# A change to a kernel

A Trainium2 kernel in Tile. Each change is traced through the code before it is run; then its result is given, and at the end why.

## The inputs

From the reference program:

~~~python
kernel_name = 'mk_adaln_attn_ffn_d1_seqx_r4_ac83b5'
~~~

The reference program's inputs, by name, type and shape:

~~~text
x: float32 [2, 1024, 256]
cond_8: float32 [2, 8]
L0_cond_W_base: float32 [256, 256]
L0_cond_b_base: float32 [256]
L0_cond_As: float32 [8, 16, 256]
L0_cond_Bs: float32 [8, 256, 16]
L0_attn_in_proj_w: float32 [1024, 256]
L0_attn_out_proj_w: float32 [256, 512]
L0_attn_conv_w_f: float32 [512, 4]
L0_attn_conv_b_f: float32 [512]
L0_attn_x_proj_w_f: float32 [48, 512]
L0_attn_dt_proj_w_f: float32 [512, 16]
L0_attn_dt_proj_b_f: float32 [512]
L0_attn_A_log_f: float32 [512, 16]
L0_attn_D_f: float32 [512]
L0_attn_conv_w_r: float32 [512, 4]
L0_attn_conv_b_r: float32 [512]
L0_attn_x_proj_w_r: float32 [48, 512]
L0_attn_dt_proj_w_r: float32 [512, 16]
L0_attn_dt_proj_b_r: float32 [512]
L0_attn_A_log_r: float32 [512, 16]
L0_attn_D_r: float32 [512]
L0_cond2_weight: float32 [8, 256, 256]
L0_cond2_mask: float32 [256, 256]
L0_cond2_bias: float32 [256]
L0_ffn_Wg: float32 [256, 8]
L0_ffn_bg: float32 [8]
L0_ffn_W1: float32 [8, 256, 1024]
L0_ffn_W2: float32 [8, 1024, 256]
L0_ffn_W3: float32 [8, 256, 1024]
~~~

## The kernel

This version passes the check below. Parts that the changes do not touch are left out, as marked.

~~~python
from contextlib import ExitStack
from functools import partial
import concourse.bass as bass
import concourse.tile as tile
from concourse import mybir
from concourse.bass import ds, ts
from concourse.masks import make_identity, make_upper_triangular
from concourse._compat import with_exitstack
F32 = mybir.dt.float32
BF16 = mybir.dt.bfloat16
I32 = mybir.dt.int32
AF = mybir.ActivationFunctionType
# ... lines 13 to 15 left out
P = 128
B, L, DM = 2, 1024, 256
NT = B * L
DI, NS, DTR, DC = 512, 16, 16, 4
NE, HF = 8, 1024
TC = 512
KD = DM // P
KI = DI // P
# ... lines 24 to 26 left out
QW = 32
NI = P // QW
NG = NS // NI
NQ = DI // QW
# ... lines 31 to 38 left out
WBUFS = 3
SURE_FULL, SURE_MIXED, STRIDE = 23, 3, 6
EXEC = list(range(FIRST))
for n in range(SURE_FULL):
    EXEC.append(FIRST + n)
    if n % STRIDE == STRIDE - 1:
        EXEC.append(FULL + n // STRIDE)
# ... lines 46 to 73 left out
):
    nc = tc.nc
    const = ctx.enter_context(tc.tile_pool(name="const", bufs=1))
    ident = const.tile([P, P], F32, name="ident")
    make_identity(nc, ident)
# ... lines 79 to 81 left out
    c2_bias_sb = const.tile([P, KD], F32, name="c2_bias_sb")
    moe_dram = ctx.enter_context(tc.tile_pool(name="moe_dram", bufs=1, space=bass.MemoryType.DRAM))
    yrows = moe_dram.tile([NT + P, DM], F32, name="yrows")
    xrows = moe_dram.tile([NT + P, DM], F32, name="xrows")
    xrows0 = moe_dram.tile([L, DM], F32, name="xrows0")
    in_eff = const.tile([P, B, KD, 2 * DI], F32, name="in_eff")
    xp = const.tile([P, KI, L + 2 * PADX], F32, name="xp")
    wg_sb = const.tile([P, KD, NE], F32, name="wg_sb")
    bg_sb = const.tile([P, NE], F32, name="bg_sb")
    logits = const.tile([P, NTT, NE], F32, name="logits")
    consumed = const.tile([P, NE], F32, name="consumed")
    eid = const.tile([P, WBUFS + FULL], F32, name="eid")
    ctl = const.tile([P, 2, FULL], I32, name="ctl")
    ctl_half = const.tile([P, NE], I32, name="ctl_half")
    used = const.tile([P, 1], I32, name="used")
    pair = ctx.enter_context(tc.tile_pool(name="pair", bufs=2))
    small = ctx.enter_context(tc.tile_pool(name="small", bufs=2))
    mamba = ExitStack()
    dram = mamba.enter_context(tc.tile_pool(name="dram", bufs=2, space=bass.MemoryType.DRAM))
    mconst = mamba.enter_context(tc.tile_pool(name="mconst", bufs=1))
    in_bias = mconst.tile([P, 2 * KI], F32, name="in_bias")
    out_projT_sb = mconst.tile([P, KI, DM], F32, name="out_projT_sb")
    fold = mconst.tile([P, QW], F32, name="fold")
    dirs = []
    for tag, (conv_w, conv_b, xprojT, dtprojT, dt_b, a_log, d_skip) in (("f", dir_f), ("r", dir_r)):
        dirs.append(
            dict(
                conv_w=mconst.tile([P, KI, DC], F32, name=f"conv_w_{tag}"),
                conv_b=mconst.tile([P, KI], F32, name=f"conv_b_{tag}"),
                xprojT=mconst.tile([P, KI, XROWS], F32, name=f"xprojT_{tag}"),
                dtprojT=mconst.tile([XROWS, DI], F32, name=f"dtprojT_{tag}"),
# ... lines 113 to 119 stand in the diff
        conv_w, conv_b, xprojT, dtprojT, dt_b, a_log, d_skip = (dir_f, dir_r)[rev]
        w = dirs[rev]
        eng.dma_start(w["conv_w"], conv_w.rearrange("(k p) c -> p k c", p=P))
        eng.dma_start(w["conv_b"], conv_b)
        eng.dma_start(w["xprojT"], xprojT.rearrange("(k p) m -> p k m", p=P))
        eng.dma_start(w["dtprojT"][ROW_DT : ROW_DT + DTR, :], dtprojT)
        eng.dma_start(w["dt_b"], dt_b)
        for i in range(NI):
            eng.dma_start(
                w["a"][ts(i, QW)], a_log[:, ts(i, NG)].rearrange("(g c) s -> c g s", c=QW)
            )
        eng.dma_start(w["d"], d_skip)
# ... lines 132 to 143 stand in the diff
            nc.gpsimd.tensor_scalar(
                cdiag[:, d, k, :], ident, dirs[rev]["conv_w"][:, d, k : k + 1], None, ALU.mult
            )
    def turn_diagonals(rev, d):
        for k in range(DC):
            tap = dirs[rev]["conv_w"][:, d, k : k + 1]
            nc.scalar.activation(cdiag[:, d, k, :], ident, AF.Identity, scale=tap)
    own = dict(reuse_waits="tile")
    ps_b = mamba.enter_context(tc.tile_pool(name="ps_b", bufs=1, space=PSUM, **own))
    ps_a = mamba.enter_context(tc.tile_pool(name="ps_a", bufs=2, space=PSUM, **own))
    ps_y = mamba.enter_context(tc.tile_pool(name="ps_y", bufs=1, space=PSUM, **own))
    ps_m = mamba.enter_context(tc.tile_pool(name="ps_m", bufs=1, space=PSUM, **own))
    banks_of = {"da": ps_a, "yp": ps_y, "mm": ps_m}
    first_banks = []
    def bank(name):
        tag = first_banks.pop(0) if first_banks else "mm"
        return banks_of[tag].tile([P, TC], F32, tag=tag, name=name)
    traced = nc.cur_bb.bb.instructions
    pinned = {}
    def pin(start):
        no_sync = mybir.DependencyInfo(
            mybir.DependencyClass.NoSync, mybir.DependencyReason.DATA
        )
        for ins in traced[start:]:
            if ins.engine in pinned:
                tc.add_manual_dep(ins, pinned[ins.engine], no_sync, reason="in order")
            pinned[ins.engine] = ins.name
    mark = len(traced)
    early = ExitStack()
    c2 = early.enter_context(tc.tile_pool(name="c2", bufs=1))
    fsb = early.enter_context(tc.tile_pool(name="fold_sb", bufs=1))
# ... lines 175 to 184 left out
    spread_w = fsb.tile([QW, NI, QW], F32, name="spread_w")
    in_projT_sb = pair.tile([P, KD, 2 * DI], F32, tag="sz", name="in_projT_sb")
# ... lines 187 to 218 left out
    sel = dirs[0]["dtprojT"][0:NS, :].rearrange("n (s i c) -> n s i c", s=NG, i=NI)
    nc.vector.tensor_copy(
        sel.rearrange("n s i c -> n i s c"),
        ident[0:NS, 0:NS]
        .rearrange("n (i s) -> n i s", s=NG)
        .unsqueeze(3)
        .to_broadcast([NS, NI, NG, QW]),
    )
    nc.vector.tensor_copy(spread_w, ident[0:QW, 0:QW].unsqueeze(1).to_broadcast([QW, NI, QW]))
    nc.vector.tensor_reduce(fold, ident.rearrange("p (i c) -> p c i", c=QW), AX.X, ALU.add)
    first_banks += ["yp"]
    as_ps = bank("as_ps")[:, 0:DM]
    for k in range(KD):
        nc.tensor.transpose(as_ps[:, ts(k, P)], asT_sb[:, k, :], ident)
    nc.vector.tensor_copy(as_sb, as_ps)
    def effective_product(b, m, pw):
        for k in range(KD):
# ... lines 236 to 239 left out
            nc.tensor.matmul(
                pw[:, cols], w_baseT_sb[:, k, ts(m, P)], ident, start=False, stop=True
# ... lines 242 to 251 left out
    def bias_product(n, pib):
        for m in range(KI):
# ... lines 254 to 262 left out
    def make_wbot(n):
        for b, g in [wbot.pop(0) for _ in range(n)]:
# ... lines 265 to 273 left out
    first_banks += ["da", "da", "mm", "yp", "da"]
# ... lines 275 to 278 left out
    for k in range(KD):
        pe = bank(f"pe_0_{k}_0")
        in_product(0, k, 0, pe)
        (nc.vector.tensor_copy, nc.scalar.copy)[k](in_eff[:, 0, k, 0:DI], pe)
    pib = bank("pib_0")[:, 0:KI]
    bias_product(0, pib)
    nc.vector.tensor_copy(in_bias[:, 0:KI], pib)
    ready_a(0)
    ready_d(0)
    AHEAD = 2
    order = []
    for b in range(B):
        order += [(b, 0, c) for c in range(NCH)] + [(b, 1, c) for c in reversed(range(NCH))]
    nblk = len(order)
    total = nblk * NQ
# ... lines 294 to 298 left out
    def step(product, act=(), hold=1, vector=(), pool=(), then=()):
        return dict(
            product=product,
            act=list(act),
            hold=hold,
# ... lines 304 to 308 left out
    def step_in(b, c, m):
        box = {}
        def product():
            box["ps"] = bank(f"px_{b}_{c}_{m}")
            project(box["ps"], b, m, ds(b * L + c * TC, TC))
        def evict():
            nc.scalar.activation(
                xp[:, m, ds(PADX + c * TC, TC)],
                box["ps"],
                AF.Identity,
                bias=in_bias[:, m : m + 1],
            )
        return step(product, [evict])
    szs = {}
    def step_gate(i, m):
        b, rev, c = order[i]
        box = {}
        def product():
            if m == 0:
                szs[i] = pair.tile([P, KI, TC], F32, tag="sz", name=f"sz_{i}")
            box["ps"] = bank(f"pz_{i}_{m}")
            project(box["ps"], b, KI + m, ds(b * L + c * TC, TC))
        def evict():
            nc.scalar.activation(
                szs[i][:, m, :], box["ps"], AF.Identity, bias=in_bias[:, KI + m : KI + m + 1]
            )
        return step(product, [evict])
    blocks = {}
    def steps_prepare(i, spares={}):
        b, rev, c = order[i]
        w = dirs[rev]
        nm = f"{b}_{rev}_{c}"
        blk = blocks[i] = {}
        blk["xc"] = xc = pair.tile([P, KI, TC], F32, tag="xc", name=f"xc_{nm}")
        out = []
        def conv(d):
            box = {}
            def product():
                box["ps"] = bank(f"pcv_{nm}_{d}")
                for k in range(DC):
                    off = c * TC + (2 * PADX - k if rev else k)
                    nc.tensor.matmul(
                        box["ps"],
                        cdiag[:, d, k, :],
                        xp[:, d, ds(off, TC)],
                        start=(k == 0),
                        stop=(k == DC - 1),
                    )
            def evict():
                nc.scalar.activation(
# ... lines 359 to 377 stand in the diff
            box = {}
            def product():
                box["ps"] = bank(f"pd_{nm}")
                ks = FIRST_TURN if i == 0 else range(KI)
                for k in ks:
                    nc.tensor.matmul(
                        box["ps"][0:XROWS, :],
                        w["xprojT"][:, k, :],
                        xc[:, k, :],
                        start=(k == ks[0]),
                        stop=(k == ks[-1]),
                    )
            def evict():
                blk["xdbl"] = small.tile([XROWS, TC], F32, tag="xdbl", name=f"xdbl_{nm}")
                nc.scalar.copy(blk["xdbl"], box["ps"][0:XROWS, :])
            def write_c():
                blk["crow"] = dram.tile([NI, NG * TC], F32, tag="crow", name=f"crow_{nm}")
                nc.sync.dma_start(
                    blk["crow"].rearrange("i (s t) -> (i s) t", s=NG),
                    blk["xdbl"][ROW_C : ROW_C + NS, :],
                )
            def read_c(k):
                assert ("hb", i) not in taken
                if k == 0:
                    blk["c4"] = pair.tile([P, NG, TC], F32, tag="c4", name=f"c4_{nm}")
                nc.sync.dma_start(
                    blk["c4"][ts(k, QW)].rearrange("c s t -> c (s t)"),
                    blk["crow"][k : k + 1, :].to_broadcast([QW, NG * TC]),
                )
            reads = [partial(read_c, k) for k in range(NI)]
            st = step(product, [evict], then=[write_c, *([None] if i != 1 else []), *reads])
            st["ready"] = lambda: blk.get("gated") == KI
            return st
        def delta(d, spare=None):
            box = {}
            def product():
                box["ps"] = bank(f"pt_{nm}_{d}")
# ... lines 415 to 421 left out
                if d == 0:
                    blk["rows"] = dram.tile([2, DI, TC], F32, tag="rows", name=f"rows_{nm}")
            def tile_(tag):
                if spare:
                    box[tag] = spare[:, ("dt", "u", "ev", "av").index(tag), :]
                    return box[tag]
                box[tag] = small.tile([P, TC], F32, tag=tag, name=f"{tag}_{nm}_{d}")
                return box[tag]
            bias = w["dt_b"][:, d : d + 1]
            def evict1():
                nc.scalar.activation(tile_("dt"), box["ps"], AF.Relu, bias=bias)
            def evict2():
                nc.scalar.activation(tile_("ev"), box["ps"], AF.Abs, bias=bias)
            def act1():
                nc.scalar.activation(box["ev"], box["ev"], AF.Exp, scale=-1.0)
            def act2():
                nc.scalar.activation(tile_("u"), box["ev"], AF.Identity, bias=1.0)
            def act3():
                nc.scalar.activation(tile_("av"), box["u"], AF.Ln)
            def act4():
                nc.scalar.activation(box["u"], box["u"], AF.Identity, bias=-1.0)
            def add1():
                nc.gpsimd.tensor_tensor(box["ev"], box["ev"], box["u"], ALU.subtract)
            def add2():
                nc.gpsimd.tensor_tensor(box["av"], box["av"], box["ev"], ALU.add)
            def add3():
                nc.gpsimd.tensor_tensor(box["dt"], box["dt"], box["av"], ALU.add)
            def add4():
                nc.gpsimd.tensor_tensor(box["u"], box["dt"], xc[:, d, :], ALU.mult)
            def write1():
                nc.sync.dma_start(blk["rows"][0, ts(d, P), :], box["dt"])
            def write2():
                blk["wrote"] = nc.sync.dma_start(blk["rows"][1, ts(d, P), :], box["u"])
                blk["written"] = d + 1
            return dict(
                step(
                    product,
                    [evict1, evict2, act1, act2, act3, act4],
                    hold=2,
                    pool=[add1, add2, add3, add4],
                    then=[write1, write2],
                ),
                box=box,
# ... lines 465 to 482 stand in the diff
                also(deltas[d], [partial(turn_diagonals, 1 - rev, d)])
        return out + deltas
    def step_out(i, m):
        b, rev, c = order[i]
        box = {}
        def product():
            assert (i, KI - 1) in taken
            box["ps"] = bank(f"po_{i}_{m}")
            for k in range(KI):
                nc.tensor.matmul(
                    box["ps"],
                    out_projT_sb[:, k, ts(m, P)],
                    ysums[c][:, k, :],
                    start=(k == 0),
                    stop=(k == KI - 1),
                )
        def evict():
            x_m = xT[:, m, ds(b * L + c * TC, TC)]
            nc.vector.tensor_tensor(x_m, x_m, box["ps"], ALU.add)
        return step(product, hold=0, vector=[evict])
    taken = set()
    states, ysums, hbs, spreads, das, quads = {}, {}, {}, {}, {}, {}
    def broadcast_b(i, ss=range(NG)):
        if 0 in ss:
            blocks[i]["b4"] = ps_b.tile([P, NG, TC], F32, tag="b4", name=f"b4_{i}")
        b4 = blocks[i]["b4"]
        for s in ss:
            nc.tensor.matmul(
                b4[:, s, :],
                sel[:, s].rearrange("n i c -> n (i c)"),
                blocks[i]["xdbl"][ROW_B : ROW_B + NS, :],
                start=True,
                stop=True,
            )
    def spread(j):
        i, g = divmod(j, NQ)
        rows = blocks[i]["rows"]
        assert blocks[i].get("written", 0) > g // NI, (i, g)
        out = []
        for w, tag in enumerate(("dt4", "dtx4")):
            t = ring.tile([P, TC], F32, tag=tag, name=f"{tag}_{j}")
            if j < 2 * AHEAD:
                for k in range(NI):
                    nc.sync.dma_start(t[ts(k, QW)], rows[w, ts(g, QW), :])
            else:
                nc.sync.dma_start(
                    t, rows[w, ts(g, QW), :].unsqueeze(0).to_broadcast([NI, QW, TC])
                )
            out.append(t)
        spreads[j] = out
    def decay(j, s):
        if j >= total:
            return
        i, g = divmod(j, NQ)
        da = das[j, s] = ps_a.tile([P, TC], F32, tag="da", name=f"da_{j}_{s}")
# ... lines 538 to 550 stand in the diff
                hb[:, s, :],
                spreads[j][1].unsqueeze(1).to_broadcast([P, s.stop - s.start, TC]),
                blocks[i]["b4"][:, s, :],
                ALU.mult,
            )
            for s in parts
        ]
    def scan(j, s):
        i, g = divmod(j, NQ)
        b, rev, c = order[i]
        turned = -1 if rev else 1
        h_s = hbs[j][:, s, ::turned]
        nc.vector.tensor_tensor_scan(
            h_s,
            das.pop((j, s))[:, ::turned],
            h_s,
            0.0 if i % NCH == 0 else states[b, rev][:, g, s : s + 1],
            ALU.mult,
            ALU.add,
        )
    def readout(j):
        i, g = divmod(j, NQ)
        b, rev, c = order[i]
        hb = hbs[j]
        if i % NCH != NCH - 1:
            nc.gpsimd.tensor_copy(states[b, rev][:, g, :], hb[:, :, 0 if rev else TC - 1])
        taken.add(("hb", i))
        if j + 1 < total:
            nc.gpsimd.tensor_tensor(hb, hb, blocks[i]["c4"], ALU.mult)
            return
        for s in range(NG):
            eng = nc.vector if s == NG - 1 else nc.gpsimd
            eng.tensor_tensor(hb[:, s, :], hb[:, s, :], blocks[i]["c4"][:, s, :], ALU.mult)
    def add_states(group):
        i, g = divmod(group[0], NQ)
        b, rev, c = order[i]
        d = g // NI
        w, xc = dirs[rev], blocks[i]["xc"]
# ... lines 589 to 595 stand in the diff
                    yp, ident, ysums[c][:, d, :], start=False, stop=False, skip_group_check=True
                )
        yp = quads[i]
        for s in range(NG):
            for j in group:
                q = j % NI
                nc.tensor.matmul(
                    yp[ts(q, QW), :],
                    fold,
                    hbs[j][:, s, :],
                    start=False,
                    stop=(s == NG - 1),
                    tile_position=(0, q * QW),
                    skip_group_check=True,
                )
        for j in group:
            del hbs[j]
    def take(i, d):
        b, rev, c = order[i]
        if not rev and d == 0:
            ysums[c] = pair.tile([P, KI, TC], F32, tag="ysum", name=f"ysum_{i}")
        yp, ysum = quads[i], ysums[c]
        taken.add((i, d))
        if rev:
            nc.vector.tensor_tensor(ysum[:, d, :], szs[i][:, d, :], yp, ALU.mult)
        else:
            nc.scalar.copy(ysum[:, d, :], yp)
    outs, b_left = {}, []
    def last_out(m, ks):
        if m not in outs:
            if m == 0:
                outs[m] = ps_m.tile([P, TC], F32, tag="mm", name="po_last_0")
            else:
                b_left.append(ps_b.tile([P, NG, TC], F32, tag="b4", name="b_left"))
                outs[m] = b_left[0][:, NG - 1, :]
        for k in ks:
            nc.tensor.matmul(
                outs[m],
                out_projT_sb[:, k, ts(m, P)],
                ysums[order[-1][2]][:, k, :],
                start=(k == 0),
                stop=(k == KI - 1),
# ... lines 638 to 651 left out
    def rows_evict(px, m):
        nc.scalar.activation(XT[:, m, :], px, AF.Identity, bias=c2_bias_sb[:, m : m + 1])
# ... lines 654 to 670 left out
    def turn_rows(pt, h):
        for q in range(2):
            for k in range(KD):
                nc.tensor.transpose(pt[:, q, ts(k, P)], XT[:, k, ts(2 * h + q, P)], ident)
    def turn_evict(pt, h):
        nc.scalar.copy(xr[:, h], pt)
# ... lines 677 to 681 left out
    def steps_rows(t):
        def banked(shape, product, evict, nm):
            box = {}
            def start():
# ... lines 686 to 688 left out
                ps = bank(nm)[:, 0:n]
# ... lines 690 to 695 left out
        for m in range(KD):
            start, evict = banked(
                [P, TC], partial(rows_product, t=t, m=m), partial(rows_evict, m=m), f"pX_{t}_{m}"
            )
            sums = [partial(rows_sum, t, k) for k in range(KD)] if m == KD - 1 else []
            out.append(step(start, [evict], pool=sums))
        start, evict = banked([P, NQC, NE], logits_product, partial(logits_evict, t=t), f"plog_{t}")
        out.append(step(start, hold=0, vector=[evict]))
        for h in range(2):
            start, evict = banked(
                [P, 2, DM], partial(turn_rows, h=h), partial(turn_evict, h=h), f"pxr_{t}_{h}"
            )
            out.append(step(start, [evict], then=[partial(write_rows, t, h, nc.sync)]))
# ... lines 709 to 746 left out
    def routing(ph, f32, bf16, hoff):
# ... lines 748 to 792 left out
        r["exp"] = [lambda: nc.scalar.activation(g2, g2, AF.Exp)]
# ... lines 794 to 825 left out
        box = {}
# ... lines 827 to 839 left out
        r["rank_out"] = [lambda: nc.scalar.copy(ranked, box["rank"])]
# ... lines 841 to 843 left out
        ends, starts, lo, hi = (f32(NE) for _ in range(4))
# ... lines 845 to 848 left out
        r["counts"] = [] if ph == 0 else [
# ... lines 850 to 852 left out
        r["counts"] += [
# ... lines 854 to 866 left out
        if ph:
            cut, halves, ends_half, move = (f32(NE) for _ in range(4))
# ... lines 869 to 876 left out
        slot = tiles(f32(NE * nt), e=NE, t=nt)
# ... lines 878 to 920 left out
        at, over, off = f32(n2), f32(n2), f32(n2)
# ... lines 922 to 924 left out
        r["blocks"] = [
# ... lines 926 to 943 left out
        after = tiles(f32(nf * NE), k=nf, e=NE)
# ... lines 945 to 960 left out
        if ph:
            HB = [P, NE, NE]
            more = tiles(f32(2), n=2)
            r["experts"] += [
# ... lines 965 to 972 left out
                lambda: V.tensor_scalar(
                    more[:, 0:1], ends[:, NE - 1 : NE], float(SURE_FULL), None, ALU.is_gt
                ),
                lambda: V.tensor_scalar(
                    more[:, 1:2], ends_half[:, NE - 1 : NE], float(2 * SURE_MIXED), None, ALU.is_gt
                ),
                lambda: V.tensor_tensor(used, more[:, 0:1], more[:, 1:2], ALU.max),
# ... lines 980 to 991 left out
        def places_hot(i):
            if ph == 0:
                return [
                    partial(
# ... lines 996 to 1014 left out
        slots = f32(5 * nb)
# ... lines 1016 to 1027 left out
        r["slots_out"] = [lambda: nc.scalar.copy(slots, box["slots"])]
# ... lines 1029 to 1078 left out
    def load_first(part):
        if not first_expert:
            first_expert.append(nc.sync.value_load(ctl[0:1, 0, 0:1], min_val=0, max_val=NE - 1))
# ... lines 1082 to 1093 left out
    def load_weights(j):
        if j < WBUFS:
            wbufs.append(
                (
                    pair.tile([P, KD, HF], F32, tag="sz", name=f"w1_{j}"),
                    pair.tile([P, KD, HF], F32, tag="xc", name=f"w3_{j}"),
# ... lines 1100 to 1111 left out
    def load_mixed(m):
        if not mixed_w:
            routed.close()
            mix = ctx.enter_context(tc.tile_pool(name="mix", bufs=1, **own))
            small_w2 = [
                small.tile([P, 2, DM], F32, tag=tag, name=f"mixed_{tag}")
                for tag in ("dt", "ev", "u", "av")
            ]
            whole = mix.tile([P, KH, DM], F32, name="mixed_w2")
            mixed_w.append(
# ... lines 1122 to 1127 left out
            mixed_w.append(
# ... lines 1129 to 1145 left out
        return [partial(part, half, which) for which in range(3) for half in range(2)]
    FIRST_TURN = (2, 3, 0, ON_PE)
    first_banks += ["da", "mm", "yp", "da"]
    for m in FIRST_TURN:
        px = bank(f"px_first_{m}")
        project(px, 0, m, ds(0, TC))
        nc.scalar.activation(
            xp[:, m, ds(PADX, TC)], px, AF.Identity, bias=in_bias[:, m : m + 1]
# ... lines 1154 to 1158 left out
    blk, w = blocks[0], dirs[0]
    xc = blk["xc"]
    make_wbot(4)
    for d in FIRST_TURN[:-1]:
        for k in range(DC):
            taps, tap = xp[:, d, ds(k, TC)], w["conv_w"][:, d, k : k + 1]
            if k == 0:
                nc.vector.tensor_scalar(xc[:, d, :], taps, tap, None, ALU.mult)
            else:
                nc.vector.scalar_tensor_tensor(
                    xc[:, d, :], taps, tap, xc[:, d, :], ALU.mult, ALU.add
                )
        nc.scalar.activation(xc[:, d, :], xc[:, d, :], AF.Silu, bias=w["conv_b"][:, d : d + 1])
    first_banks += ["da", "mm", "yp", "da", "da", "da", "da", "mm"]
# ... lines 1173 to 1177 left out
    done = nc.scalar.activation(
        xc[:, ON_PE, :], pcv, AF.Silu, bias=w["conv_b"][:, ON_PE : ON_PE + 1]
    )
    with tc.issue_after(done.ins):
        nc.scalar.preload_act_table_set("natural_log_exp_and_others")
    x_proj, d0, d1, d2, d3 = first_block[KI:]
# ... lines 1184 to 1195 left out
    first_rows = pair.tile([P, KI, TC], F32, tag="xc", name="first_rows")
    spreads[0] = [first_rows[:, w_, :] for w_ in range(2)]
    nc.scalar.copy(spreads[0][1], spread_rows("spread_x", xc[:, 0, :]))
# ... lines 1199 to 1202 left out
    t0 = {
        k: small.tile([P, TC], F32, tag=k, name=f"first_{k}") for k in ("dt", "ev", "u", "av")
    }
    bias = w["dt_b"][:, 0:1]
    nc.scalar.activation(t0["ev"], pt, AF.Abs, bias=bias)
    nc.scalar.activation(t0["ev"], t0["ev"], AF.Exp, scale=-1.0)
    nc.scalar.activation(t0["av"], t0["ev"], AF.Ln, bias=1.0)
    nc.vector.tensor_scalar(t0["dt"], pt, bias, 0.0, ALU.add, ALU.max)
    make_wbot(1)
    nc.vector.tensor_scalar(t0["u"], t0["ev"], 1.0, 1.0, ALU.add, ALU.subtract)
    nc.vector.tensor_tensor(t0["ev"], t0["ev"], t0["u"], ALU.subtract)
    nc.vector.tensor_tensor(t0["dt"], t0["dt"], t0["ev"], ALU.add)
    nc.vector.tensor_tensor(t0["dt"], t0["dt"], t0["av"], ALU.add)
# ... lines 1216 to 1221 left out
    for f in d1["act"][: d1["hold"]]:
        f()
    d2["product"]()
    for f in d2["act"][: d2["hold"]]:
        f()
    broadcast_b(0, range(2, NG))
    d3["product"]()
    for f in d3["act"][: d3["hold"]]:
        f()
    first_dt4 = spread_rows("spread_dt", t0["dt"])
    nc.vector.tensor_tensor(spreads[0][1], first_dt4, spreads[0][1], ALU.mult)
    early.close()
    hpool = mamba.enter_context(tc.tile_pool(name="hpool", bufs=4, **own))
# ... lines 1235 to 1239 left out
    nc.scalar.copy(spreads[0][0], first_dt4)
# ... lines 1241 to 1243 left out
    rest = [
        (partial(bias_product, 1), in_bias[:, KI : 2 * KI]),
        (effective_1, w_eff[:, 1].rearrange("p m c -> p (m c)")),
    ]
    rest += [(partial(in_product, 0, k, 1), in_eff[:, 0, k, DI : 2 * DI]) for k in range(KD)]
    for n in range(2):
        rest += [
            (partial(in_product, 1, k, n), in_eff[:, 1, k, ts(n, DI)]) for k in range(KD)
        ]
    def rest_product(n):
        product, out = rest.pop(0)
        first_banks.append(n)
        ps = bank(f"rest_{len(rest)}")[:, 0 : out.shape[-1]]
        product(ps)
        return lambda: nc.scalar.copy(out, ps)
    rest_evicts = [(rest_product(n), n) for n in ("yp", "mm")]
    def rest_evict():
        evict, n = rest_evicts.pop(0)
        evict()
        if rest:
            rest_evicts.append((rest_product(n), n))
    pin(mark)
    def background(i):
        b, rev, c = order[i]
        new = [k for k in range(1, nblk) if order[k][0] != order[k - 1][0]]
        first = [step_in(0, 1, m) for m in range(KI)] if i == 0 else []
        out = [step_out(i - 1, m) for m in range(KD)] if i and order[i - 1][1] else []
        between = []
        if i + 1 in new:
            between += [step_in(b + 1, 1, m) for m in range(KI)]
        if i + 2 in new:
            between += [step_in(b + 1, 0, m) for m in range(KI)]
        if i + 2 < nblk and order[i + 2][1]:
            between += [step_gate(i + 2, m) for m in range(KI)]
        if i + 1 == nblk:
            return t00[2:] + out + [rank_step] + t11 + [None, slot_step]
        *conv, x_proj, d0, d1, d2, d3 = steps_prepare(i + 1)
        assert len(conv) == KI
        deltas = [d0, d1, d2, d3]
        tail = []
        if i + 3 == nblk:
            tail = t01[:2]
        elif i + 2 == nblk:
            between, tail = t01[2:] + t00[:1], t00[1:2]
        rest = [x_proj]
        for st in deltas:
            rest += [st, between.pop(0) if between else None]
        return first + conv[:2] + out + conv[2:] + rest + between + tail
    t01, t00, t11 = (steps_rows(t) for t in (1, 0, NCH + 1))
    extra = {}
    def beside(i, g, **what):
        at = extra.setdefault(i * NQ + g, dict(sp=[], act=[], vector=[], pool=[]))
        for k, fs in what.items():
# ... lines 1297 to 1304 stand in the diff
        nc.sync.dma_start(out_projT_sb, out_projT.rearrange("(k p) m -> p k m", p=P))
        nc.sync.dma_start(wg_sb, wg.rearrange("(k p) e -> p k e", p=P))
        nc.sync.dma_start(bg_sb, bg.partition_broadcast(P))
    beside(0, 8, sp=[load_last])
    r0 = {}
    def route_first():
        slots = [
            small.tile([P, TC], F32, tag=tag, name=f"route_{tag}") for tag in ("dt", "ev", "u")
        ]
        free = [0] * len(slots)
        def f32(n):
            k = next(k for k in range(len(slots)) if free[k] + n <= TC)
            free[k] += n
            return slots[k][:, free[k] - n : free[k]]
        half = small.tile([P, 2 * TC], BF16, tag="av", name="route_av")
        used = [0]
        def bf16(n):
            used[0] += n
            assert used[0] <= 2 * TC
            return half[:, used[0] - n : used[0]]
        hoff = [
            small.tile([P, NT0, P], BF16, tag=tag, name=f"hoff_0_{tag}") for tag in ("dt", "ev")
        ]
        r0.update(routing(0, f32, bf16, hoff))
        r0["xg"] = small.tile([P, 2, DM], F32, tag="u", name="xg_first")
        halves = small.tile([P, 2, DM], F32, tag="av", name="zeros")
        nc.gpsimd.memset(halves[:, 0, :], 0.0)
        r0["zeros"] = halves[:, 0, :]
        r0["xs"] = halves[:, 1, :].rearrange("p (k t) -> p k t", k=KD)
    def zero(t0, n):
        nc.sync.dma_start(
            yrows[ds(t0 * P, n * P), :].rearrange("(t p) m -> p t m", p=P),
# ... lines 1337 to 1353 left out
    last_block = nblk - 1
    for k in range(4):
        beside(last_block, 1 + k, sp=[partial(zero, k * NTT // 4, NTT // 4)])
    beside(last_block, 5, sp=[zero_spare])
    beside(last_block, 0, act=[route_first])
    beside(last_block, 1, vector=run("first"))
    beside(last_block, 2, vector=run("second"))
    beside(last_block, 3, vector=run("picked", "cum"))
    beside(last_block, 4, act=run("exp"))
    beside(last_block, 5, pool=run("denominator"))
    beside(last_block, 6, vector=run("inverse", "counts", "ends"))
    beside(last_block, 7, vector=run("places"), pool=run("gates"))
    beside(last_block, 8, vector=run("blocks"))
    beside(last_block, 9, vector=run("experts"), pool=run("hot_0"))
    beside(last_block, 10, pool=run("hot_1", "values"))
    beside(last_block, 13, pool=run("index") + [lambda: gather(0, r0["xg"][:, 0, :])])
    beside(last_block, 14, pool=[lambda: gather(1, r0["xg"][:, 1, :])])
    for k in range(4):
        beside(last_block, 11 + k, sp=[partial(load_first, k)])
    beside(last_block, 14, sp=[lambda: load_weights(1)])
    ACT_CAP, POOL_CAP = 4, 2
    steps, held = [], 0
    act_q, old_q, pool_q, vec_q, takes, sp_q = [], [], [], [], {}, {}
    def begin(st):
        nonlocal held
        st["product"]()
        held = st["hold"] + len(st["vector"])
        for one in [st, *st.get("also", ())]:
            for k, f in enumerate(one["act"]):
                frees = one is st and k < st["hold"]
                act_q.append((f, frees, one if k == len(one["act"]) - 1 else None))
        vec_q.extend(st["vector"])
    def next_step():
        if steps and (not steps[0] or not held and steps[0]["ready"]()):
            st = steps.pop(0)
            if st:
                begin(st)
    def after_act(j, st):
        if st["pool"]:
            pool_q.extend((f, st if k == len(st["pool"]) - 1 else None) for k, f in enumerate(st["pool"]))
        else:
            after_pool(j, st)
    def after_pool(j, st):
# ... lines 1397 to 1402 stand in the diff
        f()
        held -= frees
        if st:
            after_act(j, st)
    box1 = d1["box"]
    def ln1():
        box1["av"] = small.tile([P, TC], F32, tag="av", name="first_av_1")
        nc.scalar.activation(box1["av"], box1["ev"], AF.Ln, bias=1.0)
    def less1():
        box1["u"] = small.tile([P, TC], F32, tag="u", name="first_u_1")
        nc.gpsimd.tensor_scalar(box1["u"], box1["ev"], 1.0, 1.0, ALU.add, ALU.subtract)
    pool_q += [(less1, None)] + [(f, d1 if f is d1["pool"][-1] else None) for f in d1["pool"]]
    act_q += [(d1["act"][d1["hold"]], False, None), (ln1, False, None)]
    for st in (d2, d3):
        old_q += [(f, False, st if f is st["act"][-1] else None) for f in st["act"][st["hold"] :]]
    START = 1
    for j in range(total):
        mark = len(traced)
        i, g = divmod(j, NQ)
        if j == max(START, i * NQ):
            steps += background(i)
        for f in sp_q.pop(j, ()):
            f()
        if j + AHEAD < total:
            spread(j + AHEAD)
        more = extra.pop(j, dict(sp=[], act=[], vector=[], pool=[]))
        for f in more["sp"]:
            f()
        injects = inject(j)
        injects.pop(0)()
        if ("act", j) in takes:
            act_q.insert(0, (takes.pop(("act", j)), False, None))
# ... lines 1435 to 1443 stand in the diff
            f()
        if g == NQ - 1 and i + 1 < nblk:
            broadcast_b(i + 1)
        if j != START:
            next_step()
        if j and g % 2 == 0:
            add_states((j - 2, j - 1))
            i0, g0 = divmod(j - 2, NQ)
            if g0 % NI == NI - 2:
                rev0 = order[i0][1]
                takes["vec" if rev0 else "act", j + 1 if rev0 else j + 2] = partial(
                    take, i0, g0 // NI
                )
        if j + KD >= total:
            last_out(j + KD - total, range(KI - 1))
        for s in range(NG):
            scan(j, s)
            if injects:
                injects.pop(0)()
            if not j and s in (1, NG - 1):
                rest_evict()
            if s >= NG - 2 and late:
                late.pop(0)()
            decay(j + (s + 2) // NG, (s + 2) % NG)
            if s == NG - 1 and ("vec", j) in takes:
                takes.pop(("vec", j))()
            if s == NG - 2:
                for f in more["vector"]:
                    f()
            elif s == NG - 1 and vec_q:
                vec_q.pop(0)()
# ... lines 1475 to 1480 stand in the diff
                after_pool(j, st)
        for f in more["pool"]:
            f()
        readout(j)
        pin(mark)
    assert not (steps or act_q or pool_q or vec_q or sp_q or extra or takes)
    NH = HF // TC
    GATHERS = 3
    ROUTED = FIRST - GATHERS + 1
    TURNS = [*EXEC[ROUTED : SURE - 1], *range(FULL, NBLK)]
    HALVES = [ts(i, HALF) for i in range(2)]
    def hidden(j, n, xs, pa, pb, h):
        if j >= FULL:
            for which, ps in enumerate((pa, pb)):
                for k in range(KD):
                    for i, at in enumerate(HALVES):
                        nc.tensor.matmul(
                            ps[at, :],
                            xs[:, k, at],
                            mixed_w[i][which][:, k, ts(n, TC)],
                            start=(k == 0),
                            stop=(k == KD - 1),
                            tile_position=(0, i * HALF),
                            skip_group_check=True,
                        )
        w1_sb, w3_sb, _ = wbufs[j % WBUFS]
        for w_sb, ps in ((w1_sb, pa), (w3_sb, pb)) if j < FULL else ():
            if j in TURNS:
                for k in range(KD):
                    nc.tensor.matmul(
                        ps, xs[:, k, :], w_sb[:, k, ts(n, TC)], start=(k == 0), stop=(k == KD - 1)
# ... lines 1512 to 1522 left out
        nc.scalar.activation(h, pa, AF.Silu)
# ... lines 1524 to 1526 left out
    add_states((total - 2, total - 1))
# ... lines 1528 to 1530 left out
    for k in range(KD):
        nc.tensor.transpose(pt[:, k, :], xg[:, ts(k, P)], ident)
    nc.vector.tensor_copy(r0["xs"], pt)
    take(nblk - 1, KI - 1)
    h_first = small.tile([P, TC], F32, tag="dt", name="h_0_0")
    hidden(0, 0, r0["xs"], b_left[0][:, 1, :], b_left[0][:, 2, :], h_first)
    for m in range(KD):
        last_out(m, range(KI - 1, KI))
# ... lines 1539 to 1546 left out
    moe = routed.enter_context(tc.tile_pool(name="moe", bufs=1, **own))
# ... lines 1548 to 1550 left out
    def scale(j):
# ... lines 1552 to 1554 left out
    def turn(j):
        xg = coming.pop(j)
        pt = ps_t.tile([P, KD, P], F32, tag="t", name=f"pxs_{j}")
        for k in range(KD):
            nc.tensor.transpose(pt[:, k, :], xg[:, ts(k, P)], ident)
# ... lines 1560 to 1562 left out
    def first_layer(j, n, xs, h):
        pa = ps_ab.tile([P, TC], F32, tag="pa", name=f"pA_{j}_{n}")
        pb = ps_ab.tile([P, TC], F32, tag="pb", name=f"pB_{j}_{n}")
# ... lines 1566 to 1576 left out
    def second_layer(j, h):
        po = ps_o.tile([P, DM], F32, tag="po", name=f"pO_{j}")
        for k in range(KH):
# ... lines 1580 to 1585 left out
            for i, at in enumerate(HALVES):
                nc.tensor.matmul(
# ... lines 1588 to 1591 left out
                    skip_group_check=True,
# ... lines 1593 to 1595 left out
        nc.scalar.copy(y, po)
# ... lines 1597 to 1613 left out
    def made_of(dtype, n):
        made.append(moe.tile([P, n], dtype, name=f"route_{len(made)}"))
        return made[-1]
    hoff = [moe.tile([P, NTT, P], BF16, name=f"hoff_1_{i}") for i in range(2)]
    r1 = routing(1, partial(made_of, F32), partial(made_of, BF16), hoff)
# ... lines 1619 to 1621 left out
        r1["slots"](ps_o.tile([P, 5 * (NBLK - FIRST)], F32, tag="po", name="pslot_1"))
    slices = [
# ... lines 1624 to 1627 left out
        r1["rank_out"] + r1["counts"] + r1["ends"] + r1["places"],
        r1["blocks"][:3],
        r1["blocks"][3:],
# ... lines 1631 to 1638 left out
    def route(j):
        if j and slices:
            for f in slices.pop(0):
# ... lines 1642 to 1645 left out
    xs, before = r0["xs"], None
    parts = []
    for x, j in enumerate(EXEC[:SURE]):
        if x + 1 < SURE:
            scale(EXEC[x + 1])
# ... lines 1651 to 1658 left out
        if not x:
            for m in range(KD):
                px = ps_t.tile([P, TC], F32, tag="t", name=f"pX_{last_t}_{m}")
# ... lines 1662 to 1669 left out
        if not x:
# ... lines 1671 to 1673 left out
            for k in range(2):
                pt = ps_t.tile([P, 2, DM], F32, tag="t", name=f"pxr_{last_t}_{k}")
# ... lines 1676 to 1680 left out
        if x:
            done = EXEC[x - 1]
            second_layer(done, before)
            if done + WBUFS < FIRST + SURE_FULL:
                load_weights(done + WBUFS)
            if done == FIRST - 2 or FULL <= done < FULL + SURE_MIXED - 1:
                parts += load_mixed(done - FULL + 1 if done >= FULL else 0)
            if parts:
                parts.pop(0)()
        route(x)
        before = turn_hidden(j, h) if j in TURNS else h
    assert not parts
# ... lines 1693 to 1695 left out
    with tc.If(more_blocks > 0):
        for j in EXEC[SURE:]:
# ... lines 1698 to 1703 left out
            scale(j)
# ... lines 1705 to 1713 left out
    for t in range(NTC):
        yr = yrs[t // NCH][:, ts(t % NCH, NQC), :]
        for m in range(KD):
            pt = ps_ab.tile([P, TC], F32, tag="pa" if m == 0 else "pb", name=f"pyT_{t}_{m}")
            for q in range(NQC):
                nc.tensor.transpose(pt[:, ts(q, P)], yr[:, q, ts(m, P)], ident)
# ... lines 1720 to 1722 left out
def kernel(**inputs):
# ... lines 1724 to 1770 left out
    per_dir = ("conv_w", "conv_b", "xprojT", "dtprojT", "dt_b", "a_log", "d_skip")
# ... lines 1772 to 1784 left out
~~~

## The check

Each version is built for the chip and then run in the instruction-level simulator with its race detector on. The run must end, and the outputs must be finite and agree with the reference within bounds. A version can fail by a data race, a semaphore race, a deadlock, NaN or inf, wrong values, a read of memory that it has not written, or a refusal by the build. The simulator fills memory that was never written with NaN and refuses most reads of bytes that still belong to an earlier tile. Tile gives a tile its slot at its first write; tiles of one tag take their slots in the order in which the code first writes them, while other ready work may be reordered; a deadlock over slots is found when the kernel is built. The race detector takes semaphore waits and drains, with what follows from them, as order. Queue order serves between TensorE's matmuls and transposes, except in the row-tile case below; on another engine it does not order a compute instruction's write after an earlier compute instruction's read, whatever the distance. It also counts as data races, when nothing orders them, two engines on one PSUM bank and 32-partition quadrant, reads included; two matmuls from different row tiles of one tiling mode into one bank and quadrant; and two Pool instructions in which different Q7 cores both read or both write the same 16 partitions, the cores being counted from each operand's start partition. A wait on an engine's compute instruction covers its earlier compute instructions. Most reads of SBUF or PSUM bytes last written under another tensor's name are refused, padding included.

## Change 1, to the kernel above

~~~diff
--- before.py
+++ after.py
@@ -113,7 +113,6 @@
                 dt_b=mconst.tile([P, KI], F32, name=f"dt_b_{tag}"),
                 a=mconst.tile([P, NQ, NG], F32, name=f"a_{tag}"),
                 d=mconst.tile([P, KI], F32, name=f"d_{tag}"),
-                ddiag=mconst.tile([P, KI, P], F32, name=f"ddiag_{tag}"),
             )
         )
     def load_dir(rev, eng):
@@ -132,12 +131,17 @@
     def ready_a(rev):
         a = dirs[rev]["a"]
         nc.scalar.activation(a, a, AF.Exp)
-    def ready_d(rev, ds_=range(KI)):
-        w = dirs[rev]
-        if 0 in ds_:
-            nc.gpsimd.tensor_scalar(w["a"], w["a"], -1.0, None, ALU.mult)
-        for d in ds_:
-            nc.gpsimd.tensor_scalar(w["ddiag"][:, d, :], ident, w["d"][:, d : d + 1], None, ALU.mult)
+    ddiag = mconst.tile([P, KI, P], F32, name="ddiag")
+    b_last = mconst.tile([P, TC], F32, name="b_last")
+    def ready_d(rev):
+        a, d_skip = dirs[rev]["a"], dirs[rev]["d"]
+        nc.gpsimd.tensor_scalar(a, a, -1.0, None, ALU.mult)
+        for d in range(KI) if not rev else ():
+            nc.gpsimd.tensor_scalar(ddiag[:, d, :], ident, d_skip[:, d : d + 1], None, ALU.mult)
+    def turn_d(rev, d):
+        nc.scalar.activation(
+            ddiag[:, d, :], ident, AF.Identity, scale=dirs[rev]["d"][:, d : d + 1]
+        )
     cdiag = mconst.tile([P, KI, DC, P], F32, name="cdiag")
     def conv_diagonals(rev, d):
         for k in range(DC):
@@ -359,19 +363,14 @@
                     xc[:, d, :], box["ps"], AF.Identity, bias=w["conv_b"][:, d : d + 1]
                 )
             return step(product, [evict])
-        def silu(v, tag, counts=0):
-            box = {}
-            def act1():
-                box["e"] = small.tile([P, TC], F32, tag=tag, name=f"silu_{tag}_{nm}")
-                nc.scalar.activation(box["e"], v, AF.Exp, scale=-1.0)
-            def act2():
-                nc.scalar.activation(box["e"], box["e"], AF.Ln, bias=1.0)
-            def act3():
-                nc.scalar.activation(box["e"], box["e"], AF.Exp, scale=-1.0)
-            def multiply():
-                nc.gpsimd.tensor_tensor(v, v, box["e"], ALU.mult)
+        def silu(v, counts=0):
+            def act():
+                done = nc.scalar.activation(v, v, AF.Silu)
+                with tc.issue_after(done.ins):
+                    nc.scalar.preload_act_table_set("natural_log_exp_and_others")
                 blk["gated"] = blk.get("gated", 0) + counts
-            return [act1, act2, act3], multiply
+            act.alone = True
+            return [act]
         def also(st, acts, *pool):
             st.setdefault("also", []).append(step(None, acts, pool=pool))
         def x_proj():
@@ -465,18 +464,13 @@
             )
         out += [conv(d) for d in range(KI)]
         if i:
-            tags = ("ev", "u", "av", "dt")
-            for d, tag in enumerate(tags):
-                acts, multiply = silu(xc[:, d, :], tag, 1)
-                out[d]["act"] += acts
-                out[d]["pool"].append(multiply)
-                if rev and d in (1, 2):
-                    also(out[d], *silu(szs[i][:, d - 1, :], tags[d - 1]))
-            out[-1]["hold"] = len(out[-1]["act"])
+            for d in (1, 3):
+                two = slice(d - 1, d + 1)
+                out[d]["act"] += silu(xc[:, two, :], 2)
+                if rev:
+                    also(out[d], silu(szs[i][:, two, :]))
+            out[-1]["hold"] = 1
         out.append(x_proj())
-        if rev:
-            for d in (2, 3):
-                also(out[-1], *silu(szs[i][:, d, :], tags[d]))
         deltas = [delta(d, spares.get(d)) for d in range(KI)]
         if i + 1 < nblk and order[i + 1][1] != rev:
             for d in range(KI):
@@ -538,13 +532,26 @@
         a = dirs[order[i][1]]["a"]
         dt4 = first_dt4 if (j, s) in ((0, 0), (0, 1)) else spreads[j][0]
         nc.scalar.activation(da, dt4, AF.Exp, scale=a[:, g, s : s + 1])
+    def new_hb(j):
+        hbs[j] = hpool.tile([P, NG, TC], F32, tag="hb", name=f"hb_{j}")
+        return hbs[j]
+    shared = set()
+    def share(j):
+        shared.add(j)
+        nc.gpsimd.tensor_tensor(
+            new_hb(j)[:, NG - 1, :], spreads[j][1], b_last, ALU.mult
+        )
+    def keep_b(i):
+        nc.scalar.copy(b_last, blocks[i]["b4"][:, NG - 1, :])
     def inject(j):
         i, g = divmod(j, NQ)
         b, rev, c = order[i]
         if i % NCH == 0 and g == 0:
             states[b, rev] = small.tile([P, NQ, NG], F32, tag="state", name=f"state_{i}")
-        hb = hbs[j] = hpool.tile([P, NG, TC], F32, tag="hb", name=f"hb_{j}")
+        hb = new_hb(j) if j not in hbs else hbs[j]
         parts = [slice(s, s + 1) for s in range(NG)] if g == 0 else [slice(0, NG)]
+        if j in shared:
+            parts = [slice(0, NG - 1)]
         return [
             partial(
                 nc.vector.tensor_tensor,
@@ -589,7 +596,7 @@
         if g % NI == 0:
             yp = quads[i] = ps_y.tile([P, TC], F32, tag="yp", name=f"yp_{i}_{d}")
             nc.tensor.matmul(
-                yp, w["ddiag"][:, d, :], xc[:, d, :], start=True, stop=False, skip_group_check=True
+                yp, ddiag[:, d, :], xc[:, d, :], start=True, stop=False, skip_group_check=True
             )
             if rev:
                 nc.tensor.matmul(
@@ -1297,8 +1304,11 @@
             at[k] += fs
     beside(5, 0, pool=[routing_constants])
     beside(0, 2, sp=[lambda: load_dir(1, nc.sync)])
-    beside(0, 5, act=[lambda: ready_a(1)], pool=[lambda: ready_d(1, (0, 1))])
-    beside(0, 6, pool=[lambda: ready_d(1, (2, 3))])
+    beside(0, 5, act=[lambda: ready_a(1)], pool=[lambda: ready_d(1)])
+    for i in range(nblk - 1):
+        if order[i + 1][1] != order[i][1]:
+            for d in range(KI):
+                beside(i, NI * d + 3, act=[partial(turn_d, order[i + 1][1], d)])
     for k in range(2):
         beside(0, 5 + k, sp=[partial(load_x, L + k * TC, TC)])
     def load_last():
@@ -1397,6 +1407,8 @@
         for k, f in enumerate(st["then"]):
             if f:
                 sp_q.setdefault(j + (1 if st["pool"] else 1 + k), []).append(f)
+    def alone():
+        return bool(act_q) and getattr(act_q[0][0], "alone", False)
     def next_act(j):
         nonlocal held
         f, frees, st = (act_q or old_q).pop(0)
@@ -1435,9 +1447,16 @@
         if j == 1:
             rest_evict()
             rest_evict()
-        for _ in range(min(ACT_CAP if j > 1 else 2, len(act_q) + len(old_q))):
-            next_act(j)
-        late = [partial(next_act, j)] * min(2, len(act_q) + len(old_q))
+        if not g:
+            keep_b(i)
+        for n in range(ACT_CAP if j > 1 else 2):
+            if alone():
+                if not n:
+                    next_act(j)
+                break
+            if act_q or old_q:
+                next_act(j)
+        late = [lambda j=j: None if alone() or not (act_q or old_q) else next_act(j)] * 2
         if j < 2:
             late = [rest_evict] * 2
         for f in more["act"]:
@@ -1475,6 +1494,13 @@
                 held -= 1
         if j == START:
             next_step()
+        if (
+            j + 1 < total
+            and (j + 1) % NI
+            and (len(pool_q) < POOL_CAP if j else False)
+            and not more["pool"]
+        ):
+            share(j + 1)
         for f, st in [pool_q.pop(0) for _ in range(min(POOL_CAP if j else 5, len(pool_q)))]:
             f()
             if st:
~~~

### Trace

1. Hunks in order.
- `ddiag_{tag}` per direction is dropped; one `ddiag` and `b_last` [P, 512] F32 enter `mconst`.
- `ready_d` builds forward diagonals only; `turn_d` rewrites `ddiag[:, d]` on the scalar queue.
- `silu` becomes one in-place `AF.Silu` with `act.alone = True`; it covers two `d` at once, for `xc` and, in reverse blocks, `szs`.
- `out[-1]["hold"] = 1`; the x_proj extras go.
- `new_hb`, `share`, `keep_b`: Pool may write `hb[:, 3, :]` of the next quad, from `b_last`.
- `turn_d` is hung at `NI * d + 3` of blocks before a direction change.
- `alone()` limits the act loop; `late` now looks at the queue when run.
- `share(j + 1)` goes before Pool's own queue.

2. Shared `ddiag`: is it overwritten before its last read? NI=4, NQ=16, eight blocks f f r r f f r r. `add_states` reads `ddiag[:, d]` when `g0 = 4d`, which is iteration g = 4d+2. `turn_d` sits at g = 4d+3, so d=0 is read at g 2 and written at g 3; d=3 at 14 and 15. The next read is g 2 of the following block. Tile orders both accesses; `load_dir(1)` at (0,2) precedes the first turn at block 1. Sound.

3. `b_last` and `share`: `keep_b(i)` runs at g=0. `share(j + 1)` needs `(j + 1) % NI` nonzero, so it never crosses into the next block; the first possible is `share(2)`, after `keep_b(0)`. Its operands are SBUF only, legal for Pool. `keep_b` reads PSUM bank `b4[:, 3]` on ScalarE while VectorE injects from `b4`. Tile orders same-bank pairs within a tensor.

4. `hb` slots: `hb_{j+1}` takes the slot of `hb_{j-3}`, whose `add_states` was issued at iteration j-1 or j-2. `inject` narrows to `slice(0, NG - 1)`, so all four states get written. No cycle there.

5. Gating: `gated` becomes 2, then 4, equal to KI, after the second pair. The evictions of both members precede each silu in `act_q`. The data is right, but is the pace? `next_step` starts at most one step per iteration, and only with `held` at 0 and `ready()` true.

6. Pace in a reverse preparation, conv0 at t. Late work evicts conv0 at t and conv1 at t+1. At t+2 the silu of `xc` runs alone; conv2 starts; `act_q` is [silu sz, evict2], so late is blocked. At t+3 silu sz runs, but `next_step` finds held=1: a stall; late evicts conv2. At t+4 conv3; t+5 silu, then x_proj; t+6 silu sz heads the queue, evict_x comes only in late: a second stall. d0 is at t+7. In the old code the same preparation loses one slot (conv3's four acts), so d0 was at t+6.

7. A take also delays an alone act: `act_q.insert(0, ...)` runs the take at n=0, then `if alone():` breaks at n=1. Forward takes fall at g 2, 6, 10, 14.

8. Block 5 (j 80 to 95) prepares block 6 (reverse). Block 4's steps end at 79: its silu is put off from 70 to 71 by a take, x_proj 71, d0 72, last gate 79. Then: conv0 80, conv1 81; at 82 the take runs and silu waits, conv2 starts; 83 silu, held, stall; 84 silu sz, stall, late evict2; 85 conv3; 86 take, silu put off, x_proj not ready, stall; 87 silu, x_proj; 88 silu sz, stall; 89 d0. The eight delta and gate steps fill 89 to 96; the tail `t01[:2]` takes 97 and 98.

9. Block 6's list therefore begins at 99: conv0 99, conv1 100, conv2 101, stall 102, conv3 103, x_proj 104, stall 105, d0 106. Is `spread(112)` at j=110 in time? d0's four remaining acts run at 107, the adds at 107 and 108, the writes at 109. The assert on `written` holds. Deltas with `between` occupy 106 to 113, and the tail `t00[1:2]` is at 114.

10. Block 7's list, `t00[2:] + out + [rank_step] + t11 + [None, slot_step]`, then runs: logits of t=0 at 115, turns 116 and 117, outs 118 and 119, rank 120, t11 121 to 125, None 126, slot 127. The 29 steps of lists 5 and 6 had 32 slots (80 to 111), so three stalls were affordable; there are six.

11. What consumes these at fixed places? `beside(last_block, 1, vector=run("first"))` is j=113; "places" is j=119; `run("index")` is j=125. In the old pace lists 5 and 6 together lose three slots, so the logits step begins at 112, its vector eviction comes in that iteration, rank is at 117 and slot at 124: each just ahead of its consumer. Now the t=0 logits are written at 115, after the routing at 113; `ranked` is written by `r["rank_out"]` from 120 on, after "places" at 119; `slots` at 127, after "index" at 125.

12. Does Tile repair that? Its dependencies follow the order in which the code writes instructions: a read traced first gets a write-after-read edge, not a wait for the later write. So routing would read bytes no instruction has filled. The body of `routing` is left out, so which logits phase 0 takes is not printed; `run` placed from g 1, and `t01, t00` being finished first, indicate t=0 and t=1. `ranked` and `slots` come from `f32`, slices of `route_dt`, `route_ev`, `route_u`, laid over slots that held older `small` tiles. Reading those before writing is refused; the t=0 part of `logits` would still hold NaN fill.

13. Another effect: at 127 a `bank()` of tag "mm" for `slot_step` would come after `po_last_0`, taken at 126 by `last_out(0, ...)` and finished only after the loop. `ps_m` has one buffer. Whether `slot_step` uses `bank` is left out, and the scheduler may get round it. Possible, not certain. The final assert is met with slot at 127 only if its eviction fits in late; that cannot be settled either.

14. Weighing: the shared diagonals and `share` hold. The one-per-iteration silu costs about three iterations before the last block, whose routing stands at fixed iterations. Reads of routing data ahead of their writes follow on every schedule. A slot deadlock or a tripped assert at build is the next likeliest. Forecast: a read of never-written or stale bytes.

Verdict before the run: it reads memory that it has not written, or goes out of bounds (chance of passing: 9 in 100).

### Result

The version deadlocked.

~~~text
DeadlockException: Deadlock detected!
Tile pslot_5008 (needed by I-5009, InstMatmult from kernel.py::1027) is waiting for a slot of tag 'mm' of pool 'ps_m' (bufs=1); all of that tag's slots are held by po_last_0_4986.
Tile w1_2_5181 (needed by I-5193, InstDMACopy from kernel.py::1115) is waiting for a slot of tag 'sz' of pool 'pair' (bufs=2); all of that tag's slots are held by sz_7_3613, w1_1_4958.
If the tiles on a line above must be live at the same time, raise bufs= for their tag or give some of them another tag.
  line 1798, in kernel: with tile.TileContext(nc) as tc:
~~~

## Trying a fix

Steps 6 to 10 and 13 foresaw it. `pslot`, begun at 127, asks for the one `mm` slot held by `po_last_0` since 126. The `w1_2` line likely follows: Pool waits on the slots, so `take` never frees `sz_7`. The act loop must stop stalling steps.

~~~diff
--- before.py
+++ after.py
@@ -1450,9 +1450,10 @@
         if not g:
             keep_b(i)
+        lone = 0
         for n in range(ACT_CAP if j > 1 else 2):
             if alone():
-                if not n:
-                    next_act(j)
-                break
+                if lone:
+                    break
+                lone = 1
             if act_q or old_q:
                 next_act(j)
~~~

One silu per iteration may now follow a take and precede evictions. In block 5, conv2 falls at 82, conv3 at 83, x_proj at 84, d0 at 85; both lists end by 109. Block 7's logits then start at 112, rank at 117, slot at 124, before `po_last_0` at 126 and the index at 125. The risk is an error in left-out lines or in values that the deadlock hid. Chance of passing: 80 in 100.

The patched version passed the check.

The patched version passed; it was not run on a chip. The run confirms that the kept pace cures the deadlock. That Pool waiting on the slots keeps `sz_7` held is a guess that the count speaks against: "index" is traced on Pool at 125, before `pslot` at 127, and a read traced first does not wait for a later write. What holds back the `take` after the loop, and with it the release of `sz_7` and `po_last_0`, is the order that `pin` fixes: the matmuls of `add_states` and `last_out` after the loop come behind `pslot`'s matmul on TensorE. The patch gives up the act burst's rule that a silu comes first and alone: one may follow a take and precede evictions. `late` still stops at a silu, another place to mend. `share` and the shared `ddiag` passed only together with the rest.

## Why change 1 failed

The rule that decides the case comes from the check's text: tiles of one tag are first written in the order in which the code writes them. A tile whose last use is traced after the loop therefore blocks its one-buffer tag, until that use is done, for every tile that comes behind it. The wait becomes a deadlock where that last use cannot be scheduled before the instruction that waits for the slot; the message shows that this was so here, and the printed `pin`, which keeps each engine's instructions in the order written, shows by which dependencies. Before the change the same tag served both, and only the pace protected it: lists 5 and 6 together lost only the three slots that they could spare, so the last block's list began on time.

On a chip. The build stops while the instructions are being ordered, so no program exists and nothing reaches a chip.

The trace in hindsight. Step 13 named the collision on the one-buffer `ps_m` but closed it as "Possible, not certain", supposing that the scheduler "may get round it". Step 14 then ranked a read in simulation first. A slot deadlock is found while building, before any read can be simulated, so it had to be weighed first once slot 127 against 126 had been counted. The printed default tag of `bank`, `bufs=1` and `j + KD >= total` showed the clash. That `slot_step` takes this tag, and that nothing gets round the wait, were the remaining suppositions, and the message confirms both.

Steps 6 to 10 hold on recount. Step 12's refusal of reads, which step 14 says follows "on every schedule", was never reached; its extent also rested on the unprinted body of `routing`. In the patched version the same count puts logits, rank and slot at 112, 117 and 124, ahead of the iterations that step 11 gives for their consumers.

To carry over. When a change puts extra waits into a hand-paced step queue, recount the iteration at which each late step takes its slot, and compare it with the iterations at which fixed-place tiles take the slots of the same tag. If a late step now comes behind a tile that is held for long, ask whether that tile's last use can still go ahead of the step. If it cannot, and the tag has one buffer, the build stops before any fault of the simulated run can show.
